# A change to a kernel

A Trainium2 kernel in Tile for eight cores. Each change is traced through the code before it is run; then its result is given, and at the end why.

## The inputs

From the reference program:

~~~python
kernel_name = 'mk_adj_resnorm_d2_adj_512_ea45e1'
~~~

The reference program's inputs, by name, type and shape, before any split over the cores:

~~~text
x: bfloat16 [3327, 512]
adj: bfloat16 [3327, 3327]
L0_gnn_W: bfloat16 [4, 512, 128]
L0_gnn_b: bfloat16 [4, 128]
L0_gnn_a_self: bfloat16 [4, 128]
L0_gnn_a_neigh: bfloat16 [4, 128]
L1_gnn_W_sa: bfloat16 [512, 512]
L1_gnn_a_sa: bfloat16 [1, 1024]
L1_gnn_W_gcnb: bfloat16 [512, 512]
L1_gnn_b_gcnb: bfloat16 [512]
L1_gnn_Wa: bfloat16 [1, 1024]
L1_gnn_ba: bfloat16 [1]
L1_gnn_Wb: bfloat16 [1, 1024]
L1_gnn_bb: bfloat16 [1]
~~~

## The kernel

This version passes the check below.

~~~python
from concourse import mybir
import concourse.bass as bass
from concourse import bass_isa
from concourse.expressions import smin
from concourse.masks import make_identity
BF = mybir.dt.bfloat16
F32 = mybir.dt.float32
ALU = mybir.AluOpType
AF = mybir.ActivationFunctionType
ET = mybir.EngineType
GROUPS = [list(range(8))]
D = 512
H = 4
NR = 416
NJ = [128, 128, 128, 32]
OFF = [0, 128, 288, 256]
POOL_SLOTS = {0, 2, 4, 6, 9, 12, 14, 17, 19, 22}
def ti(s):
    return 3 * (s % 8) + s // 8 if s < 24 else s
def input_shard_spec():
    return {}
def kernel(tc, ins, outs):
    nc = tc.nc
    with tc.manual_schedule(engines={ET.PE, ET.Activation, ET.DVE, ET.Pool, ET.SP}):
        body(tc, nc, ins, outs[0])
def body(tc, nc, ins, out):
    x, adj = ins["x"], ins["adj"]
    pid = nc.partition_id()
    q0 = pid * 128
    ra = pid * 16 + 3072
    rb = smin(pid * 16 + 3200, 3311)
    ctx = []
    def open_pool(**k):
        p = tc.tile_pool(**k)
        ctx.append(p)
        return p.__enter__()
    cst = open_pool(name="cst", bufs=1)
    pp = open_pool(name="psum", bufs=8, space=bass.MemoryType.PSUM)
    work = open_pool(name="work", bufs=2)
    ppool = open_pool(name="ppool", bufs=10)
    def bank(dt=F32):
        return pp.tile([128, 512 if dt == F32 else 1024], dt, name="bank", tag="bank")
    warm = cst.tile([128, D], BF, name="warm")
    nc.vector.memset(warm[:], 0.0)
    A3 = cst.tile([128, 3328], BF, name="A3")
    nc.vector.memset(A3[:], 0.0)
    W0 = cst.tile([128, H, 4, 128], BF, name="W0")
    nc.scalar.dma_start(out=W0[:], in_=ins["L0_gnn_W"][:, :, :].rearrange("h (p c) o -> p h c o", c=4))
    sm = cst.tile([8, 128], BF, name="sm")
    brow = cst.tile([1, 2, D], BF, name="brow")
    Xo = cst.tile([128, 4, D], BF, name="Xo")
    nc.gpsimd.memset(Xo[:, 3, :], 0.0)
    xm = x[0:3072, :].rearrange("(j q) f -> q j f", j=3)
    am = adj[0:3072, :].rearrange("(j q) f -> q j f", j=3)
    nc.sync.dma_start(out=sm[0:4, :], in_=ins["L0_gnn_a_self"][:, :])
    nc.scalar.dma_start(out=sm[4:8, :], in_=ins["L0_gnn_a_neigh"][:, :])
    nc.sync.dma_start(out=Xo[:, 0:3, :], in_=xm[bass.ds(q0, 128), :, :])
    nc.sync.dma_start(out=Xo[0:16, 3, :], in_=x[bass.ds(ra, 16), :])
    nc.sync.dma_start(out=Xo[16:32, 3, :], in_=x[bass.ds(rb, 16), :])
    Ac = [cst.tile([128, 3, 1024 if cc < 3 else 256], BF, name=f"Ac{cc}", tag=f"big{cc}") for cc in range(4)]
    def load_a(eng, cc):
        lo, w = 1024 * cc, (1024 if cc < 3 else 255)
        eng.dma_start(out=Ac[cc][:, :, 0:w], in_=am[bass.ds(q0, 128), :, lo:lo + w])
    load_a(nc.sync, 0)
    nc.sync.dma_start(out=A3[0:16, 0:3327], in_=adj[bass.ds(ra, 16), :])
    nc.sync.dma_start(out=A3[16:32, 0:3327], in_=adj[bass.ds(rb, 16), :])
    nc.scalar.dma_start(out=brow[:, 0, :], in_=ins["L0_gnn_b"][:, :].rearrange("(a h) o -> a (h o)", a=1))
    ident = cst.tile([128, 128], BF, name="ident")
    make_identity(nc, ident[:])
    ones = cst.tile([128, 128], BF, name="ones")
    nc.vector.memset(ones[:], 1.0)
    def filler(k, n=512):
        bw = bank()
        for _ in range(k):
            nc.tensor.matmul(bw[:, 0:n], lhsT=warm[:, 0:128], rhs=warm[:, 0:n], start=True, stop=True)
    filler(12)
    mhalf = cst.tile([128, 1], F32, name="mhalf")
    nc.vector.memset(mhalf[:], -0.5)
    town = cst.tile([128, 4, H], F32, name="town")
    nc.vector.memset(town[:], 0.0)
    sown = cst.tile([128, 4, H], F32, name="sown")
    nc.vector.memset(sown[:], 0.0)
    A25 = cst.tile([128, 4, 128], BF, name="A25")
    nc.gpsimd.memset(A25[:], 0.0)
    def arow(s, j):
        if s == 25:
            return A25[:, j, :]
        if j == 3:
            return A3[:, 128 * s:128 * s + 128]
        return Ac[s // 8][:, j, 128 * (s % 8):128 * (s % 8) + 128]
    aT = cst.tile([128, 8], BF, name="aT")
    b = bank(BF)
    nc.tensor.transpose(b[:, 0:8], sm[:], ident[:8, :8])
    nc.vector.tensor_copy(aT[:], b[:, 0:8])
    def wT_mm(src):
        bs = []
        for h2 in range(2):
            b = bank(BF)
            for hi in range(2):
                for c in range(4):
                    nc.tensor.transpose(b[:, 512 * hi + 128 * c:512 * hi + 128 * c + 128], src(c, 2 * h2 + hi), ident[:])
            bs.append(b)
        return bs
    def wT_ev(bs, dst, engs):
        for h2, b in enumerate(bs):
            dv = dst[:, 2 * h2:2 * h2 + 2, :].rearrange("p a b -> p (a b)")
            if engs[h2] == 0:
                nc.vector.tensor_copy(dv, b[:])
            else:
                nc.scalar.copy(dv, b[:])
    W0T = cst.tile([128, 4, D], BF, name="W0T", tag="WT")
    wT_ev(wT_mm(lambda c, h: W0[:, h, c, :]), W0T, (0, 1))
    XT = cst.tile([128, 4, NR], BF, name="XT", tag="XT")
    for c2 in range(2):
        b = bank(BF)
        bv = b[:].rearrange("p (c n) -> p c n", c=2)
        for ci in range(2):
            for j in range(4):
                nc.tensor.transpose(bv[:, ci, OFF[j]:OFF[j] + NJ[j]], Xo[:, j, (2 * c2 + ci):D:4], ident[:, :NJ[j]])
        nc.vector.tensor_copy(XT[:, 2 * c2:2 * c2 + 2, :], bv[:, :, 0:NR])
    filler(2, 384)
    b = bank()
    Wa = cst.tile([128, 4, 8], BF, name="Wa")
    bv = b[:, 0:32].rearrange("p (c k) -> p c k", c=4)
    for h in range(H):
        for c in range(4):
            nc.tensor.matmul(bv[:, c, h:8:4], lhsT=W0T[:, h, 128 * c:128 * c + 128], rhs=aT[:, h:8:4], start=True, stop=True)
    nc.vector.tensor_copy(Wa[:], bv)
    tall = cst.tile([128, 26, H], F32, name="tall")
    FA = [cst.tile([128, 8 if j < 3 else 2, 516], BF, name=f"FA{j}", tag=f"fa{j}") for j in range(4)]
    AT = cst.tile([128, 26, NR], BF, name="AT")
    abank = {}
    def build_mm(s0):
        b = bank(BF)
        bv = b[:].rearrange("p (c n) -> p c n", c=2)
        for si in range(2):
            for j in range(4):
                nc.tensor.transpose(bv[:, si, OFF[j]:OFF[j] + NJ[j]], arow(s0 + si, j), ident[:, :NJ[j]])
        abank[s0] = bv
    def build_ev(s0, eng):
        if eng == 0:
            nc.vector.tensor_copy(AT[:, s0:s0 + 2, :], abank[s0][:, :, 0:NR])
        else:
            nc.scalar.copy(AT[:, s0:s0 + 2, :], abank[s0][:, :, 0:NR])
    filler(2, 384)
    with tc.collective(replica_groups=GROUPS, shared_outs=[tall[:]] + [f[:] for f in FA], sems=5) as cc:
        sem = cc.sems
        b = bank()
        for j in range(4):
            for c in range(4):
                nc.tensor.matmul(b[:NJ[j], 8 * j:8 * j + 8], lhsT=XT[:, c, OFF[j]:OFF[j] + NJ[j]], rhs=Wa[:, c, :],
                                 start=c == 0, stop=c == 3)
        nc.vector.tensor_copy(town[:, 0:3, :], b[:, 0:24].rearrange("p (j h) -> p j h", h=8)[:, :, 4:8])
        nc.vector.tensor_copy(town[0:32, 3, :], b[0:32, 28:32])
        nc.vector.memset(Ac[1][0:1, 0, 0:2], 0.0)
        inc = cc.remote_dma_broadcast_einops(
            tall[:, 0:24, :].rearrange("p (r j) h -> p r (j h)", j=3), town[:, 0:3, :].rearrange("p j h -> p (j h)"),
            remote_sem=sem[0], repeat="R p f -> S p R f")
        inc += cc.remote_dma_broadcast_einops(tall[:, 24, :], town[0:16, 3, :], remote_sem=sem[0], repeat="R p f -> S (R p) f")
        inc += cc.remote_dma_broadcast_einops(tall[:, 25, :], town[16:32, 3, :], remote_sem=sem[0], repeat="R p f -> S (R p) f")
        nc.vector.tensor_copy(sown[:, 0:3, :], b[:, 0:24].rearrange("p (j h) -> p j h", h=8)[:, :, 0:4])
        nc.vector.tensor_copy(sown[0:32, 3, :], b[0:32, 24:28])
        wown = cst.tile([128, 4, H], F32, name="wown")
        nc.vector.tensor_scalar(wown[:], town[:], 40.0, -40.0, ALU.min, ALU.max)
        nc.scalar.activation(wown[:], wown[:], AF.Exp)
        u = cst.tile([128, H, NR], BF, name="u", tag="u")
        sB = []
        def own_s(h):
            b = bank()
            for c in range(4):
                nc.tensor.matmul(b[:, 0:NR], lhsT=Wa[:, c, h:h + 1].to_broadcast([128, 128]), rhs=XT[:, c, :], start=c == 0, stop=c == 3)
            if h < 3:
                nc.scalar.activation(u[:, h, :], b[:, 0:NR], AF.Exp, scale=0.8)
            else:
                sB.append(b)
        finc = {}
        fbank = {}
        def feats_mm(j):
            n = NJ[j]
            b = bank()
            for c in range(4):
                nc.tensor.matmul(b[:n, :], lhsT=XT[:, c, OFF[j]:OFF[j] + n], rhs=W0[:, :, c, :], start=c == 0, stop=False)
            nc.tensor.matmul(b[:n, :], lhsT=ones[0:1, 0:n], rhs=brow[:, 0, :], start=False, stop=True)
            fbank[j] = b
        def feats(j):
            n = NJ[j]
            b = fbank[j]
            f = cst.tile([128, H, 129], BF, name=f"fo{j}", tag=f"fo{j}")
            nc.vector.tensor_tensor(f[:n, :, 0:128], b[:n, :].rearrange("p (h o) -> p h o", h=H),
                                    wown[:n, j, :].unsqueeze(2).to_broadcast([n, H, 128]), ALU.mult)
            nc.vector.tensor_copy(f[:n, :, 128:129], wown[:n, j, :].unsqueeze(2))
            fs = f[:].rearrange("p h o -> p (h o)")
            if j < 3:
                finc[j] = cc.remote_dma_broadcast_einops(FA[j][:], fs, remote_sem=sem[1 + j], repeat="R p f -> S p R f")
            else:
                i0 = cc.remote_dma_broadcast_einops(FA[3][:, 0, :], fs[0:16], remote_sem=sem[4], repeat="R p f -> S (R p) f")
                i0 += cc.remote_dma_broadcast_einops(FA[3][:, 1, :], fs[16:32], remote_sem=sem[4], repeat="R p f -> S (R p) f")
                finc[3] = i0
        own_s(0)
        own_s(3)
        own_s(1)
        cc.wait_inc(sem[0], inc, acquire=[tall[:]])
        nt8 = cst.tile([128, 26, H], F32, name="nt8")
        nc.vector.tensor_scalar(nt8[:], tall[:], -0.8, None, ALU.mult)
        v = cst.tile([128, 26, H], F32, name="v")
        nc.scalar.activation(v[:], nt8[:], AF.Exp)
        own_s(2)
        build_mm(0)
        load_a(nc.sync, 1)
        build_mm(2)
        feats_mm(0)
        build_mm(4)
        feats_mm(1)
        build_mm(6)
        feats_mm(2)
        feats_mm(3)
        acc = [bank() for _ in range(4)]
        accR = bank()
        def aslice(jn, h):
            q = 4 * jn + h
            return acc[q // 3], 129 * (q % 3)
        pend = []
        done = [0, 0]
        def flush():
            for (P, f) in pend:
                for h in range(H):
                    nc.tensor.matmul(accR[32 * h:32 * h + 32, 0:129], lhsT=P[:, h, OFF[3]:OFF[3] + 32], rhs=f[:, 129 * h:129 * h + 129],
                                     start=done[1] == 0, stop=done[1] == 25, tile_position=(0, 32 * h), skip_group_check=True)
                done[1] += 1
            pend.clear()
        def mm(s, P):
            f = FA[s // 8][:, s % 8, :]
            for jn in range(3):
                for h in range(H):
                    a, o = aslice(jn, h)
                    nc.tensor.matmul(a[:, o:o + 129], lhsT=P[:, h, OFF[jn]:OFF[jn] + 128], rhs=f[:, 129 * h:129 * h + 129],
                                     start=(done[0] == 0 and o == 0), stop=done[0] == 25, skip_group_check=True)
            done[0] += 1
            pend.append((P, f))
            if done[0] in (5, 10, 15, 20, 23, 26):
                flush()
        Ps, Pts, rrs = {}, {}, {}
        due = []
        WsT = cst.tile([128, 4, D], BF, name="WsT", tag="WT")
        Wsa = cst.tile([128, 4, D], BF, name="Wsa")
        aT1 = cst.tile([128, 24], BF, name="aT1")
        V = cst.tile([128, 4, 4], BF, name="V")
        def act_r(i):
            rrs[i] = work.tile([128, NR], F32, name="rr", bufs=3)
            nc.scalar.activation(rrs[i][:], sB[0][:, 0:NR], AF.Relu, bias=tall[:, ti(i), 3:4])
        def mask(i):
            P = ppool.tile([128, H, NR], BF, name="P", tag="P")
            eng = nc.gpsimd if i in POOL_SLOTS else nc.vector
            eng.tensor_tensor(P[:], Pts.pop(i)[:], AT[:, i, :].unsqueeze(1).to_broadcast([128, H, NR]), ALU.mult)
            Ps[i] = P
            due.append((i + (4 if i in POOL_SLOTS and i < 20 else 3 if i in POOL_SLOTS else 1), i))
            due.sort()
        def step(i):
            if i % 2 == 0 and i + 8 < 26:
                build_mm(i + 8)
            Pts[i] = work.tile([128, H, NR], BF, name="Pt", tag="Pt", bufs=4)
            if i + 1 < 26:
                act_r(i + 1)
            nc.scalar.activation(Pts[i][:, 3, :], rrs.pop(i)[:], AF.Exp, scale=0.8, bias=nt8[:, ti(i), 3:4])
            if i % 2 == 1 and i >= 3 and i + 5 < 26:
                build_ev(i + 5, 0 if i in (7, 13) else 1)
            for h in range(3):
                nc.vector.tensor_scalar(Pts[i][:, h, :], u[:, h, :], v[:, ti(i), h:h + 1], None, ALU.max)
            if i > 0:
                mask(i - 1)
            if i in (1, 2, 3):
                feats(i)
            for _ in range(2):
                if i >= 5 and due and due[0][0] <= i - 1:
                    s_ = due.pop(0)[1]
                    mm(s_, Ps.pop(s_))
            if i == 20:
                wsb.append(wT_mm(lambda c, o: Wsa[:, c, 128 * o:128 * o + 128]))
            if i == 24:
                b = bank(BF)
                nc.tensor.transpose(b[:, 0:24], sm1[:], ident[:24, :24])
                nc.scalar.copy(aT1[:], b[:, 0:24])
        wsb = []
        act_r(0)
        step(0)
        build_ev(0, 0)
        feats(0)
        nc.vector.memset(Ac[2][0:1, 0, 0:2], 0.0)
        load_a(nc.sync, 2)
        load_a(nc.sync, 3)
        build_ev(2, 1)
        step(1)
        build_ev(4, 1)
        step(2)
        build_ev(6, 1)
        step(3)
        for j in range(4):
            cc.wait_inc(sem[1 + j], finc[j], acquire=[FA[j][:]])
    nc.vector.memset(Wsa[0:1, 0, 0:2], 0.0)
    nc.sync.dma_start(out=Wsa[:], in_=ins["L1_gnn_W_sa"][:, :].rearrange("(c p) f -> p c f", p=128))
    Wg = cst.tile([128, 4, D], BF, name="Wg")
    nc.sync.dma_start(out=Wg[:], in_=ins["L1_gnn_W_gcnb"][:, :].rearrange("(c p) f -> p c f", p=128))
    sm1 = cst.tile([24, 128], BF, name="sm1")
    nc.sync.dma_start(out=sm1[0:8, :], in_=ins["L1_gnn_a_sa"][:, :].rearrange("a (c p) -> (a c) p", p=128))
    nc.sync.dma_start(out=sm1[8:16, :], in_=ins["L1_gnn_Wa"][:, :].rearrange("a (c p) -> (a c) p", p=128))
    nc.sync.dma_start(out=sm1[16:24, :], in_=ins["L1_gnn_Wb"][:, :].rearrange("a (c p) -> (a c) p", p=128))
    nc.sync.dma_start(out=brow[:, 1, :], in_=ins["L1_gnn_b_gcnb"][:].rearrange("(a f) -> a f", a=1))
    bab = cst.tile([1, 2], BF, name="bab")
    nc.sync.dma_start(out=bab[:, 0:1], in_=ins["L1_gnn_ba"][:].rearrange("(a f) -> a f", a=1))
    nc.sync.dma_start(out=bab[:, 1:2], in_=ins["L1_gnn_bb"][:].rearrange("(a f) -> a f", a=1))
    flg = cst.tile([1, 1], mybir.dt.int32, name="flg")
    for i in range(4, 26):
        step(i)
        if i == 6:
            tmx = cst.tile([128, 2], F32, name="tmx")
            nc.vector.tensor_reduce(tmx[:, 0:1], tall[:].rearrange("p a b -> p (a b)"), mybir.AxisListType.X, ALU.max, apply_absolute_value=True)
            nc.vector.tensor_reduce(tmx[:, 1:2], sown[:].rearrange("p a b -> p (a b)"), mybir.AxisListType.X, ALU.max, apply_absolute_value=True)
            tmb = cst.tile([128, 2], BF, name="tmb")
            nc.vector.tensor_scalar(tmb[:], tmx[:], 40.0, None, ALU.is_gt)
        if i == 8:
            bq = bank()
            for k in range(2):
                nc.tensor.matmul(bq[0:1, 0:1], lhsT=tmb[:, k:k + 1], rhs=ones[:, 0:1], start=k == 0, stop=k == 1)
            nc.vector.tensor_copy(flg[:], bq[0:1, 0:1])
        if i == 13:
            unsafe = nc.values_load(flg[0:1, 0:1], min_val=0, max_val=256)
        if i == 23:
            tc.mark_branch_hint_location("safe")
        if i == 11:
            nc.gpsimd.tensor_copy(A25[:, 0:3, 0:112], Ac[3][:, :, 128:240])
            nc.gpsimd.tensor_copy(A25[:, 0:3, 113:128], Ac[3][:, :, 240:255])
            nc.gpsimd.tensor_copy(A25[0:32, 3, 0:112], A3[0:32, 3200:3312])
            nc.gpsimd.tensor_copy(A25[0:32, 3, 113:128], A3[0:32, 3312:3327])
    mask(25)
    wT_ev(wsb[0], WsT, (1, 1))
    for _, s in due:
        if s < 25:
            mm(s, Ps.pop(s))
    flush()
    def true_max_attention():
        sown_b = cst.tile([128, H, NR], F32, name="sown_b", tag="big0")
        top = cst.tile([128, H, NR], F32, name="top", tag="big1")
        tb = lambda q, s: q[:, ti(s), :].unsqueeze(2).to_broadcast([128, H, NR])
        b = bank()
        for h in range(H):
            for c in range(4):
                nc.tensor.matmul(b[:, 0:NR], lhsT=Wa[:, c, h:h + 1].to_broadcast([128, 128]), rhs=XT[:, c, :], start=c == 0, stop=c == 3)
            nc.scalar.copy(sown_b[:, h, :], b[:, 0:NR])
        nc.gpsimd.memset(top[:], -3e38)
        tcl = work.tile([128, 26, H], F32, name="tcl", bufs=1)
        nc.vector.tensor_scalar(tcl[:], tall[:], 40.0, -40.0, ALU.min, ALU.max)
        def rowmax(at_, t_, c_, f, st):
            z = cst.tile([128, H, NR], F32, name="fz", tag="big2")
            mk = ppool.tile([128, 2 * H, NR // 2], BF, name="fm", tag="P")[:].rearrange("p a b -> p (a b)").bitcast(F32)[:, 0:NR]
            nc.gpsimd.tensor_scalar(mk, at_, 1e10, -1e10, ALU.mult, ALU.add)
            nc.gpsimd.tensor_tensor(z[:], mk.unsqueeze(1).to_broadcast([128, H, NR]), t_, ALU.add)
            nc.vector.tensor_tensor(top[:], top[:], z[:], ALU.max)
        def every(fn, head, tail):
            head(AT[:, 24, :], tb(tall, 24), tb(tcl, 24), FA[3][:, 0, :], True)
            with tc.For_i(0, 8) as r:
                for j in range(3):
                    fn(AT[:, bass.ds(r + 8 * j, 1), :].rearrange("p a n -> p (a n)"),
                       tall[:, bass.ds(3 * r + j, 1), :].rearrange("p a h -> p (a h)").unsqueeze(2).to_broadcast([128, H, NR]),
                       tcl[:, bass.ds(3 * r + j, 1), :].rearrange("p a h -> p (a h)").unsqueeze(2).to_broadcast([128, H, NR]),
                       FA[j][:, bass.ds(r, 1), :].rearrange("p a f -> p (a f)"), False)
            tail(AT[:, 25, :], tb(tall, 25), tb(tcl, 25), FA[3][:, 1, :], False)
        every(rowmax, rowmax, rowmax)
        tmax = cst.tile([128, H, NR], F32, name="fz", tag="big2")
        nc.gpsimd.partition_all_reduce(tmax[:].rearrange("p h n -> p (h n)"), top[:].rearrange("p h n -> p (h n)"), 128, bass_isa.ReduceOp.max)
        nc.vector.tensor_tensor(top[:], tmax[:], sown_b[:], ALU.add)
        nc.vector.scalar_tensor_tensor(top[:], top[:], 0.2, top[:], ALU.mult, ALU.max)
        def weigh(at_, t_, c_, f, st, dst=None):
            z = cst.tile([128, H, NR], F32, name="fz", tag="big2")
            nc.vector.tensor_tensor(z[:], sown_b[:], t_, ALU.add)
            nc.vector.scalar_tensor_tensor(z[:], z[:], 0.2, z[:], ALU.mult, ALU.max)
            nc.vector.tensor_tensor(z[:], top[:], z[:], ALU.subtract)
            nc.scalar.activation(z[:], z[:], AF.Relu)
            nc.gpsimd.tensor_tensor(z[:], z[:], c_, ALU.add)
            P = dst if dst is not None else ppool.tile([128, H, NR], BF, name="P", tag="P")
            nc.scalar.activation(P[:], z[:], AF.Exp, scale=-1.0)
            nc.gpsimd.tensor_tensor(P[:], P[:], at_.unsqueeze(1).to_broadcast([128, H, NR]), ALU.mult)
            if dst is not None:
                return
            fc = ppool.tile([128, 2 * H, NR // 2], BF, name="fc", tag="P")[:].rearrange("p a b -> p (a b)")[:, 0:516]
            nc.scalar.copy(fc, f)
            f = fc
            for jn in range(3):
                for h in range(H):
                    a, o = aslice(jn, h)
                    nc.tensor.matmul(a[:, o:o + 129], lhsT=P[:, h, OFF[jn]:OFF[jn] + 128], rhs=f[:, 129 * h:129 * h + 129],
                                     start=(st and o == 0), stop=False, skip_group_check=True)
            for h in range(H):
                nc.tensor.matmul(accR[32 * h:32 * h + 32, 0:129], lhsT=P[:, h, OFF[3]:OFF[3] + 32], rhs=f[:, 129 * h:129 * h + 129],
                                 start=st, stop=False, tile_position=(0, 32 * h), skip_group_check=True)
        every(weigh, weigh, lambda *q: weigh(*q, dst=Ps[25]))
    with tc.If(unsafe > 0, preferred_fallthrough_block=True, label="safe"):
        true_max_attention()
    mm(25, Ps.pop(25))
    bbB = cst.tile([128, D], BF, name="bbB")
    babB = cst.tile([128, 2], F32, name="babB")
    xab = cst.tile([128, 4, 2], F32, name="xab")
    cb = bank()
    nc.tensor.matmul(cb[:, 0:D], lhsT=ones[0:1, :], rhs=brow[:, 1, :], start=True, stop=True)
    cb2 = bank()
    nc.tensor.matmul(cb2[:, 0:2], lhsT=ones[0:1, :], rhs=bab[:], start=True, stop=True)
    b = bank()
    bv = b[:, 0:8].rearrange("p (c k) -> p c k", c=4)
    for c in range(4):
        for oc in range(4):
            nc.tensor.matmul(bv[:, c, :], lhsT=WsT[:, oc, 128 * c:128 * c + 128], rhs=aT1[:, oc:8:4], start=oc == 0, stop=oc == 3)
    vbank = bv
    def ln_a(y, p, eps):
        st = work.tile([128, 6], F32, name="st")
        nc.vector.bn_stats(st[p, :], y)
        return st, y, p, eps
    def ln_b(q):
        st, y, p, eps = q
        mv = work.tile([128, 2], F32, name="mv", bufs=3)
        nc.vector.bn_aggr(mv[p, :], st[p])
        rstd = work.tile([128, 1], F32, name="rstd", bufs=3)
        ve = work.tile([128, 1], F32, name="ve")
        nc.vector.tensor_scalar(ve[p, :], mv[p, 1:2], eps, None, ALU.add)
        nc.gpsimd.tensor_tensor(rstd[p, :], ve[p, :], mhalf[p, :], ALU.pow)
        return y, p, mv, rstd
    def ln_c(q, dst):
        y, p, mv, rstd = q
        nc.vector.tensor_scalar(dst, y, mv[p, 0:1], rstd[p, :], ALU.subtract, ALU.mult)
    at = cst.tile([128, 4, D], BF, name="at")
    rzs = {}
    def norm_rz(j):
        rz = rzs[j] = work.tile([128, H], F32, name="rz", bufs=4)
        if j < 3:
            h = 0
            while h < H:
                a, o = aslice(j, h)
                k = min(H - h, 3 - o // 129)
                nc.vector.reciprocal(rz[:, h:h + k], a[:, o + 128:o + 129 * k:129])
                h += k
        else:
            nc.vector.reciprocal(rz[:, 0:1], accR[:, 128:129])
    def norm_at(j):
        rz = rzs[j]
        if j < 3:
            for h in range(H):
                a, o = aslice(j, h)
                if j == 0 and h >= 2:
                    nc.vector.tensor_scalar(at[:, j, 128 * h:128 * h + 128], a[:, o:o + 128], rz[:, h:h + 1], 0.0, ALU.mult, ALU.max)
                else:
                    nc.scalar.activation(at[:, j, 128 * h:128 * h + 128], a[:, o:o + 128], AF.Relu, scale=rz[:, h:h + 1])
        else:
            for h in range(H):
                nc.scalar.activation(at[0:32, 3, 128 * h:128 * h + 128], accR[32 * h:32 * h + 32, 0:128], AF.Relu,
                                     scale=rz[32 * h:32 * h + 32, 0:1])
    x1 = cst.tile([128, 4, D], BF, name="x1")
    nc.gpsimd.memset(x1[:, 3, :], 0.0)
    x1T = cst.tile([128, 4, NR], BF, name="x1T", tag="XT")
    XA = [cst.tile([128, 8 if j < 3 else 2, D], BF, name=f"XA{j}", tag=f"big{j}") for j in range(4)]
    HA = [cst.tile([128, 8 if j < 3 else 2, D], BF, name=f"HA{j}", tag=f"fa{j}") for j in range(4)]
    sro = cst.tile([128, 4], F32, name="sro")
    nc.gpsimd.memset(sro[:], 0.0)
    sra = cst.tile([128, 26], F32, name="sra")
    nsr = cst.tile([128, 26], F32, name="nsr")
    esr = cst.tile([128, 26], F32, name="esr")
    slB = cst.tile([128, NR], F32, name="slB", tag="sB")
    esl = cst.tile([128, NR], BF, name="esl")
    e1s = {}
    def e_act(g):
        s0, ns = 4 * g, min(4, 26 - 4 * g)
        e1s[g] = work.tile([128, H, NR], BF, name="E1", tag="Pt", bufs=4)
        for k in range(ns):
            t_ = ti(s0 + k)
            nc.scalar.activation(e1s[g][:, k, :], slB[:], AF.Exp, scale=-1.0, bias=nsr[:, t_:t_ + 1])
    with tc.collective(replica_groups=GROUPS, shared_outs=[sra[:]] + [t[:] for t in XA + HA], sems=8) as cc:
        sem = cc.sems
        xinc = {}
        def send_x(j, k=0):
            if j == 0:
                cs = slice(256 * k, 256 * k + 256)
                xinc[0, k] = cc.remote_dma_broadcast_einops(XA[0][:, :, cs], x1[:, 0, cs], remote_sem=sem[1 + 4 * k], repeat="R p f -> S p R f")
            elif j < 3:
                xinc[j] = cc.remote_dma_broadcast_einops(XA[j][:], x1[:, j, :], remote_sem=sem[1 + j], repeat="R p f -> S p R f")
            else:
                i0 = cc.remote_dma_broadcast_einops(XA[3][:, 0, :], x1[0:16, 3, :], remote_sem=sem[4], repeat="R p f -> S (R p) f")
                i0 += cc.remote_dma_broadcast_einops(XA[3][:, 1, :], x1[16:32, 3, :], remote_sem=sem[4], repeat="R p f -> S (R p) f")
                xinc[3] = i0
        bsr = bank()
        ys = {}
        def y_add(j):
            n = NJ[j]
            ys[j] = work.tile([128, D], BF, name="y", bufs=3)
            nc.vector.tensor_tensor(ys[j][:n, :], at[:n, j, :], Xo[:n, j, :], ALU.add)
        def bn(j):
            ys[j] = ln_a(ys[j][:NJ[j], :], slice(0, NJ[j]), 1e-5)
        def ag(j):
            ys[j] = ln_b(ys[j])
        def x_fin(j):
            n = NJ[j]
            ln_c(ys.pop(j), x1[:n, j, :])
            if j == 0:
                send_x(0, 0)
                send_x(0, 1)
            elif j == 1:
                send_x(1)
        def x_t(j):
            n = NJ[j]
            b = bank(BF)
            bv = b[:, 0:512].rearrange("p (c n) -> p c n", c=4)
            for c in range(4):
                nc.tensor.transpose(bv[:, c, 0:n], x1[:, j, 128 * c:128 * c + 128], ident[:, :n])
            nc.scalar.copy(x1T[:, :, OFF[j]:OFF[j] + n], bv[:, :, 0:n])
        hown, hbank, hinc = {}, {}, {}
        def h_mm(j):
            n = NJ[j]
            hbank[j] = bank()
            for c in range(4):
                if j == 3:
                    for q in range(4):
                        nc.tensor.matmul(hbank[3][32 * q:32 * q + 32, 0:128], lhsT=x1T[:, c, OFF[3]:OFF[3] + 32], rhs=Wsa[:, c, 128 * q:128 * q + 128],
                                         start=c == 0, stop=c == 3, tile_position=(0, 32 * q), skip_group_check=True)
                    continue
                nc.tensor.matmul(hbank[j][:n, :], lhsT=x1T[:, c, OFF[j]:OFF[j] + n], rhs=Wsa[:, c, :], start=c == 0, stop=c == 3)
        def h_ev(j):
            n = NJ[j]
            hown[j] = cst.tile([128, D], BF, name=f"ho{j}", tag=f"fo{j}")
            if j < 3:
                nc.scalar.copy(hown[j][:], hbank[j][:])
            else:
                for q in range(4):
                    nc.scalar.copy(hown[3][0:32, 128 * q:128 * q + 128], hbank[3][32 * q:32 * q + 32, 0:128])
        def send_h(j):
            if j < 3:
                hinc[j] = cc.remote_dma_broadcast_einops(HA[j][:], hown[j][:], remote_sem=sem[6 + j // 2], repeat="R p f -> S p R f")
            else:
                i0 = cc.remote_dma_broadcast_einops(HA[3][:, 0, :], hown[3][0:16, :], remote_sem=sem[7], repeat="R p f -> S (R p) f")
                i0 += cc.remote_dma_broadcast_einops(HA[3][:, 1, :], hown[3][16:32, :], remote_sem=sem[7], repeat="R p f -> S (R p) f")
                hinc[j] = i0
        def sr_mm(j):
            n = NJ[j]
            for c in range(4):
                nc.tensor.matmul(bsr[:n, 4 * j:4 * j + 3], lhsT=x1T[:, c, OFF[j]:OFF[j] + n], rhs=V[:, c, 1:4], start=c == 0, stop=c == 3)
        norm_rz(0)
        norm_at(0)
        norm_rz(1)
        norm_at(1)
        y_add(0)
        bn(0)
        ag(0)
        norm_rz(2)
        norm_at(2)
        norm_rz(3)
        norm_at(3)
        nc.scalar.copy(V[:, :, 0:2], vbank)
        nc.scalar.copy(V[:, :, 2:4], aT1[:].rearrange("p (k i) -> p i k", i=8)[:, 4:8, 1:3])
        nc.scalar.copy(bbB[:], cb[:, 0:D])
        nc.scalar.copy(babB[:], cb2[:, 0:2])
        filler(4)
        y_add(1)
        x_fin(0)
        bn(1)
        y_add(2)
        ag(1)
        x_t(0)
        filler(3)
        bn(2)
        x_fin(1)
        y_add(3)
        ag(2)
        x_t(1)
        sr_mm(0)
        filler(1)
        h_mm(0)
        bn(3)
        x_fin(2)
        ag(3)
        x_t(2)
        h_ev(0)
        sr_mm(1)
        h_mm(1)
        x_fin(3)
        x_t(3)
        h_ev(1)
        sr_mm(2)
        sr_mm(3)
        for k in range(2):
            cc.wait_inc(sem[1 + 4 * k], xinc[0, k], acquire=[XA[0][:, :, 256 * k:256 * k + 256]])
        accT = [bank() for _ in range(4)]
        def a_half(half):
            for s in range(8):
                for c in (2 * half, 2 * half + 1):
                    nc.tensor.matmul(accT[c][:, 0:NR], lhsT=XA[0][:, s, 128 * c:128 * c + 128], rhs=AT[:, s, :], start=s == 0, stop=False)
        nc.vector.tensor_copy(sro[:, 0:3], bsr[:, 0:12:4])
        nc.vector.tensor_copy(sro[0:32, 3:4], bsr[0:32, 12:13])
        bsv = bsr[:, 0:16].rearrange("p (j k) -> p j k", k=4)
        nc.vector.tensor_tensor(xab[:, 0:3, :], bsv[:, 0:3, 1:3], babB[:].unsqueeze(1).to_broadcast([128, 3, 2]), ALU.add)
        nc.vector.tensor_tensor(xab[0:32, 3, :], bsv[0:32, 3, 1:3], babB[0:32, :], ALU.add)
        inc = cc.remote_dma_broadcast_einops(sra[:, 0:24].rearrange("p (r j) -> p r j", j=3), sro[:, 0:3], remote_sem=sem[0], repeat="R p f -> S p R f")
        inc += cc.remote_dma_broadcast_einops(sra[:, 24:25], sro[0:16, 3:4], remote_sem=sem[0], repeat="R p f -> S (R p) f")
        inc += cc.remote_dma_broadcast_einops(sra[:, 25:26], sro[16:32, 3:4], remote_sem=sem[0], repeat="R p f -> S (R p) f")
        send_x(2)
        send_x(3)
        b = bank()
        for c in range(4):
            nc.tensor.matmul(b[:, 0:NR], lhsT=V[:, c, 0:1].to_broadcast([128, 128]), rhs=x1T[:, c, :], start=c == 0, stop=c == 3)
        a_half(0)
        h_mm(2)
        h_mm(3)
        nc.scalar.activation(esl[:], b[:, 0:NR], AF.Exp, scale=-0.01)
        nc.vector.tensor_copy(slB[:], b[:, 0:NR])
        cc.wait_inc(sem[0], inc, acquire=[sra[:]])
        nc.vector.tensor_scalar(nsr[:], sra[:], -1.0, None, ALU.mult)
        nc.scalar.activation(esr[:], sra[:], AF.Exp, scale=-0.01)
        e_act(0)
        e_act(1)
        h_ev(2)
        h_ev(3)
        for j in range(4):
            send_h(j)
        for j in range(1, 4):
            cc.wait_inc(sem[1 + j], xinc[j], acquire=[XA[j][:]])
        for k in range(2):
            cc.wait_inc(sem[6 + k], hinc[2 * k] + hinc[2 * k + 1], acquire=[HA[2 * k][:], HA[2 * k + 1][:]])
    x1d = cst.tile([128, 4, D], BF, name="x1d")
    esum = cst.tile([128, NR], F32, name="esum")
    CH = ((0, 288, (0, 1, 3)), (288, NR, (2,)))
    es, eqs = [], []
    def e_dve(g):
        s0, ns = 4 * g, min(4, 26 - 4 * g)
        E1 = e1s.pop(g)
        Eq = ppool.tile([128, H, NR], BF, name="Eq", tag="P")
        E2 = work.tile([128, H, NR], BF, name="E2", tag="Pt", bufs=4)
        for k in range(ns):
            t_ = ti(s0 + k)
            nc.vector.tensor_scalar(E2[:, k, :], esl[:], esr[:, t_:t_ + 1], None, ALU.mult)
        nc.vector.tensor_tensor(E1[:, 0:ns, :], E1[:, 0:ns, :], E2[:, 0:ns, :], ALU.min)
        nc.vector.tensor_tensor(Eq[:, 0:ns, :], E1[:, 0:ns, :], AT[:, s0:s0 + ns, :], ALU.mult)
        eqs.append(Eq)
        for k in range(ns):
            es.append(Eq[:, k, :])
            if s0 + k == 1:
                nc.gpsimd.tensor_tensor(esum[:], es[0], es[1], ALU.add)
            elif 1 < s0 + k < 16:
                nc.gpsimd.tensor_tensor(esum[:], esum[:], Eq[:, k, :], ALU.add)
    def xcol(s, c):
        return XA[s // 8][:, s % 8, 128 * c:128 * c + 128]
    tsT = cst.tile([128, 4, NR], BF, name="tsT", tag="u")
    ab = cst.tile([128, 4, 2], F32, name="ab")
    gb = cst.tile([128, 4, D], BF, name="gb")
    rden = cst.tile([128, 4], F32, name="rden")
    gbk = {}
    def gates_mm(j):
        n = NJ[j]
        ns = slice(OFF[j], OFF[j] + n)
        b = bank()
        for c in range(4):
            nc.tensor.matmul(b[:n, 0:2], lhsT=tsT[:, c, ns], rhs=aT1[:, 8 + c:24:8], start=c == 0, stop=c == 3)
        g = bank()
        for c in range(4):
            if j < 3:
                nc.tensor.matmul(g[:n, :], lhsT=tsT[:, c, ns], rhs=Wg[:, c, :], start=c == 0, stop=c == 3)
            else:
                for q in range(4):
                    nc.tensor.matmul(g[32 * q:32 * q + 32, 0:128], lhsT=tsT[:, c, ns], rhs=Wg[:, c, 128 * q:128 * q + 128],
                                     start=c == 0, stop=c == 3, tile_position=(0, 32 * q), skip_group_check=True)
        gbk[j] = b, g
    gts = {}
    def gates_ev1(j):
        n = NJ[j]
        b, g = gbk.pop(j)
        nc.vector.tensor_tensor(ab[:n, j, :], b[:n, 0:2], xab[:n, j, :], ALU.add)
        nc.scalar.activation(ab[:n, j, :], ab[:n, j, :], AF.Tanh, scale=0.5)
        gt = gts[j] = work.tile([128, D], F32, name="gt", bufs=1)
        if j < 3:
            nc.vector.tensor_tensor(gt[:n, :], g[:n, :], bbB[:n, :], ALU.add)
        else:
            for q in range(4):
                nc.vector.tensor_tensor(gt[0:32, 128 * q:128 * q + 128], g[32 * q:32 * q + 32, 0:128],
                                        bbB[32 * q:32 * q + 32, 128 * q:128 * q + 128], ALU.add)
    def gates_ev2(j):
        n = NJ[j]
        nc.vector.tensor_scalar(ab[:n, j, :], ab[:n, j, :], 0.5, 0.5, ALU.mult, ALU.add)
        nc.scalar.activation(gb[:n, j, :], gts[j][:n, :], AF.Copy, scale=ab[:n, j, 1:2])
    sp, spb = {}, {}
    spool = cst.tile([128, 12, 256], BF, name="spool", tag="A3")
    def split_prep(w):
        j, k = w
        r = slice(64 * k, 64 * k + 64)
        q = sp[w] = {}
        q["xab"] = cst.tile([128, 2], F32, name=f"sxab{j}{k}")
        q["x"] = spool[:, 6 * j + 3 * k - 6, :]
        q["ab"] = cst.tile([128, 2], F32, name=f"sab{j}{k}")
        q["gb"] = spool[:, 6 * j + 3 * k - 5, :]
        q["rd"] = cst.tile([128, 1], F32, name=f"srd{j}{k}")
        for t in range(2):
            p = slice(64 * t, 64 * t + 64)
            nc.scalar.copy(q["xab"][p, :], xab[r, j, :])
            nc.scalar.mul(q["x"][p], x1[r, j, 256 * t:256 * t + 256], 2.0)
    def split_tiles(w, fn):
        o = OFF[w[0]] + 64 * w[1]
        for t in range(2):
            fn(slice(o, o + 64), slice(64 * t, 64 * t + 64), slice(256 * t, 256 * t + 256), (0, 64 * t))
    def split_gates_mm(w):
        q = sp[w]
        j, k = w
        if k == 0:
            spb[j] = bank(), bank()
        b, g = spb[j]
        q["b"], q["d"], q["g"] = b[:, 8 * k:8 * k + 2], b[:, 8 * k + 4:8 * k + 5], g[:, 256 * k:256 * k + 256]
        for c in range(4):
            split_tiles(w, lambda ns, p, f, tp: nc.tensor.matmul(q["b"][p, 0:2], lhsT=tsT[:, c, ns], rhs=aT1[:, 8 + c:24:8], start=c == 0, stop=c == 3,
                                                                 tile_position=tp, skip_group_check=True))
        for c in range(4):
            split_tiles(w, lambda ns, p, f, tp: nc.tensor.matmul(q["g"][p], lhsT=tsT[:, c, ns], rhs=Wg[:, c, f], start=c == 0, stop=c == 3,
                                                                 tile_position=tp, skip_group_check=True))
        split_tiles(w, lambda ns, p, f, tp: nc.tensor.matmul(q["d"][p, 0:1], lhsT=esb[:, ns], rhs=ones[:, 0:1], start=True, stop=True,
                                                             tile_position=tp, skip_group_check=True))
    def split_gates_ev1(w):
        q = sp[w]
        nc.vector.tensor_tensor(q["ab"][:], q["b"], q["xab"][:], ALU.add)
        nc.scalar.activation(q["ab"][:], q["ab"][:], AF.Tanh, scale=0.5)
        gt = gts[w] = work.tile([128, D], F32, name="gt", bufs=1)
        nc.vector.tensor_tensor(gt[:, 0:256], q["g"], bbS[:], ALU.add)
        nc.vector.tensor_scalar(q["rd"][:], q["d"], 1e-5, None, ALU.add)
        nc.vector.reciprocal(q["rd"][:], q["rd"][:])
    def split_gates_ev2(w):
        q = sp[w]
        nc.vector.tensor_scalar(q["ab"][:], q["ab"][:], 0.5, 0.5, ALU.mult, ALU.add)
        nc.scalar.activation(q["gb"], gts[w][:, 0:256], AF.Copy, scale=q["ab"][:, 1:2])
        nc.vector.tensor_tensor(q["rd"][:], q["rd"][:], q["ab"][:, 0:1], ALU.mult)
    def split_e_mm(w):
        q = sp[w]
        q["e"] = bank()
        for s in range(26):
            h = HA[s // 8][:, s % 8, :]
            split_tiles(w, lambda ns, p, f, tp: nc.tensor.matmul(q["e"][p, 0:256], lhsT=es[s][:, ns], rhs=h[:, f], start=s == 0, stop=s == 25,
                                                                 tile_position=tp, skip_group_check=True))
    def split_z(w):
        q = sp[w]
        z = work.tile([128, D], F32, name="z")
        sg = q["sg"] = work.tile([128, D], BF, name="sg")
        nc.vector.scalar_tensor_tensor(z[:, 0:256], q["e"][:, 0:256], q["rd"][:], q["gb"], ALU.mult, ALU.add)
        nc.scalar.activation(sg[:, 0:256], z[:, 0:256], AF.Tanh, scale=0.5)
    def split_y(w):
        q = sp[w]
        y = work.tile([128, D], BF, name="y", bufs=3)
        st = work.tile([128, 2, 6], F32, name="st2")
        nc.vector.tensor_tensor(y[:, 0:256], q["sg"][:, 0:256], q["x"], ALU.add)
        nc.vector.bn_stats(st[:, 0, :], y[:, 0:256])
        nc.vector.tensor_copy(st[0:64, 1, :], st[64:128, 0, :])
        nc.vector.tensor_copy(st[64:128, 1, :], st[0:64, 0, :])
        q["ln"] = ln_b((st, y[:, 0:256], slice(0, 128), 4e-5))
    def split_o(w):
        q = sp[w]
        q["o"] = spool[:, 6 * w[0] + 3 * w[1] - 4, :]
        ln_c(q["ln"], q["o"])
    def rda(j):
        n = NJ[j]
        nc.vector.tensor_tensor(rden[:n, j:j + 1], rden[:n, j:j + 1], ab[:n, j, 0:1], ALU.mult)
    def den(j):
        n = NJ[j]
        b = bank()
        nc.tensor.matmul(b[:n, 0:1], lhsT=esb[:, OFF[j]:OFF[j] + n], rhs=ones[:, 0:1], start=True, stop=True)
        nc.vector.tensor_scalar(rden[:n, j:j + 1], b[:n, 0:1], 1e-5, None, ALU.add)
        nc.vector.reciprocal(rden[:n, j:j + 1], rden[:n, j:j + 1])
    bbS = cst.tile([128, 256], BF, name="bbS")
    accE = {}
    zs, lns = {}, {}
    def e_mm(j, slots):
        if j not in accE:
            accE[j] = bank()
        for s in slots:
            h = HA[s // 8][:, s % 8, :]
            if j < 3:
                nc.tensor.matmul(accE[j][:], lhsT=es[s][:, OFF[j]:OFF[j] + 128], rhs=h, start=s == 0, stop=s == 25)
            else:
                for q in range(4):
                    nc.tensor.matmul(accE[3][32 * q:32 * q + 32, 0:128], lhsT=es[s][:, OFF[3]:OFF[3] + 32], rhs=h[:, 128 * q:128 * q + 128],
                                     start=s == 0, stop=s == 25, tile_position=(0, 32 * q), skip_group_check=True)
    def o_z(j):
        n = NJ[j]
        z = work.tile([128, D], F32, name="z")
        src = accE[j]
        if j == 3:
            src = work.tile([128, D], F32, name="z")
            for q in range(4):
                nc.scalar.copy(src[0:32, 128 * q:128 * q + 128], accE[3][32 * q:32 * q + 32, 0:128])
        sg = work.tile([128, D], BF, name="sg")
        for cs in (slice(0, 256), slice(256, D)):
            nc.vector.scalar_tensor_tensor(z[:n, cs], src[:n, cs], rden[:n, j:j + 1], gb[:n, j, cs], ALU.mult, ALU.add)
            nc.scalar.activation(sg[:n, cs], z[:n, cs], AF.Tanh, scale=0.5)
        zs[j] = sg
    def o_y(j):
        n = NJ[j]
        y = work.tile([128, D], BF, name="y", bufs=3)
        st = work.tile([128, 2, 6], F32, name="st2")
        for k, cs in enumerate((slice(0, 256), slice(256, D))):
            nc.vector.tensor_tensor(y[:n, cs], zs[j][:n, cs], x1d[:n, j, cs], ALU.add)
            nc.vector.bn_stats(st[:n, k, :], y[:n, cs])
        lns[j] = ln_b((st, y[:n, :], slice(0, n), 4e-5))
    oxt = {}
    def o_c(j):
        oxt[j] = cst.tile([128, D], BF, name=f"ox{j}", tag=f"fo{j}")
        ln_c(lns[j], oxt[j][:NJ[j], :])
    def evac(dst, lo, hi, accs, engs):
        for c in range(4):
            if engs[c] == 0:
                nc.vector.tensor_copy(dst[:, c, lo:hi], accs[c][:, 0:hi - lo])
            else:
                nc.scalar.copy(dst[:, c, lo:hi], accs[c][:, 0:hi - lo])
    a_half(1)
    for s in range(8, 26):
        for c in range(4):
            nc.tensor.matmul(accT[c][:, 0:NR], lhsT=xcol(s, c), rhs=AT[:, s, :], start=False, stop=s == 25)
    for g in range(7):
        if 0 < g < 6:
            e_act(g + 1)
        e_dve(g)
    nc.scalar.mul(x1d[:, 0:2, :], x1[:, 0:2, :], 2.0)
    nc.scalar.mul(x1d[0:32, 3, :], x1[0:32, 3, :], 2.0)
    for k in range(2):
        nc.scalar.copy(bbS[64 * k:64 * k + 64, :], bbB[64 * k:64 * k + 64, 256 * k:256 * k + 256])
        split_prep((2, k))
    evac(tsT, 0, NR, accT, (1, 1, 1, 1))
    e4 = work.tile([128, H, NR], BF, name="e4", tag="Pt", bufs=4)
    nc.vector.tensor_tensor(e4[:], eqs[4][:], eqs[5][:], ALU.add)
    nc.vector.tensor_tensor(e4[:, 0:2, :], e4[:, 0:2, :], e4[:, 2:4, :], ALU.add)
    nc.vector.tensor_tensor(e4[:, 0:2, :], e4[:, 0:2, :], eqs[6][:, 0:2, :], ALU.add)
    nc.vector.tensor_tensor(e4[:, 0, :], e4[:, 0, :], e4[:, 1, :], ALU.add)
    esb = cst.tile([128, NR], BF, name="esb")
    nc.vector.tensor_tensor(esb[:], e4[:, 0, :], esum[:], ALU.add)
    OA = [cst.tile([128, 8 if j < 3 else 2, D], BF, name=f"OA{j}", tag=f"big{j}") for j in range(4)]
    OS = [OA[j][:].rearrange("p a f -> p (a f)").rearrange("p (k a f) -> p k a f", k=2, f=256) for j in (1, 2)]
    om = out[0:3072, :].rearrange("(j r p) f -> j p r f", r=8, j=3, p=128)
    with tc.collective(replica_groups=GROUPS, shared_outs=[t[:] for t in OA], sems=6) as cc:
        sem = cc.sems
        def send_o(j):
            o = oxt[j]
            if j == 1:
                for k in range(2):
                    p = slice(64 * k, 64 * k + 64)
                    i0 = cc.remote_dma_broadcast_einops(OA[1][p], o[p], remote_sem=sem[1 + k], repeat="R p f -> S p R f")
                    cc.wait_inc(sem[1 + k], i0, acquire=[OA[1][p]])
                    nc.sync.dma_start(out=om[1][p], in_=OA[1][p])
            elif j == 0:
                i0 = cc.remote_dma_broadcast_einops(OA[0][:], o[:], remote_sem=sem[0], repeat="R p f -> S p R f")
                cc.wait_inc(sem[0], i0, acquire=[OA[0][:]])
                nc.sync.dma_start(out=om[0], in_=OA[0][:])
            else:
                i0 = cc.remote_dma_broadcast_einops(OA[3][:, 0, :], o[0:16], remote_sem=sem[5], repeat="R p f -> S (R p) f")
                i0 += cc.remote_dma_broadcast_einops(OA[3][:, 1, :], o[16:32], remote_sem=sem[5], repeat="R p f -> S (R p) f")
                cc.wait_inc(sem[5], i0, acquire=[OA[3][:]])
                nc.sync.dma_start(out=out[3072:3200, :], in_=OA[3][:, 0, :])
                nc.sync.dma_start(out=out[3200:3312, :], in_=OA[3][0:112, 1, :])
                nc.sync.dma_start(out=out[3312:3327, :], in_=OA[3][113:128, 1, :])
        def send_split(w):
            j, k = w
            sm_ = sem[2 * j - 1 + k]
            oa = OS[j - 1][:, k]
            i0 = cc.remote_dma_broadcast_einops(oa, sp[w]["o"], remote_sem=sm_, repeat="R p f -> S p R f")
            cc.wait_inc(sm_, i0, acquire=[oa])
            for t in range(2):
                nc.sync.dma_start(out=om[j][64 * k:64 * k + 64, :, 256 * t:256 * t + 256], in_=oa[64 * t:64 * t + 64])
        e_mm(3, range(26))
        gates_mm(3)
        gates_mm(0)
        gates_ev1(3)
        gates_ev2(3)
        for j in (3, 0, 1):
            den(j)
        rda(3)
        o_z(3)
        e_mm(0, range(26))
        o_y(3)
        gates_ev1(0)
        o_c(3)
        send_o(3)
        gates_ev2(0)
        gates_mm(1)
        rda(0)
        o_z(0)
        e_mm(1, range(26))
        o_y(0)
        gates_ev1(1)
        o_c(0)
        send_o(0)
        gates_ev2(1)
        rda(1)
        split_gates_mm((2, 0))
        split_gates_mm((2, 1))
        o_z(1)
        o_y(1)
        split_gates_ev1((2, 0))
        o_c(1)
        send_o(1)
        split_gates_ev2((2, 0))
        split_e_mm((2, 0))
        split_gates_ev1((2, 1))
        split_z((2, 0))
        split_gates_ev2((2, 1))
        split_e_mm((2, 1))
        split_y((2, 0))
        split_o((2, 0))
        send_split((2, 0))
        split_z((2, 1))
        split_y((2, 1))
        split_o((2, 1))
        send_split((2, 1))
    for p in reversed(ctx):
        p.__exit__(None, None, None)
~~~

## The check

Each version is built for the chip and then run in the instruction-level simulator with its race detector on. The run must end, and the outputs must be finite and agree with the reference within bounds. A version can fail by a data race, a semaphore race, a deadlock, NaN or inf, wrong values, a read of memory that it has not written, or a refusal by the build. The simulator fills memory that was never written with NaN and refuses most reads of bytes that still belong to an earlier tile. Tile gives a tile its slot at its first write; tiles of one tag take their slots in the order in which the code first writes them, while other ready work may be reordered; a deadlock over slots is found when the kernel is built.

## Change 1, to the kernel above

~~~diff
--- before.py
+++ after.py
@@ -250,8 +250,13 @@
             nc.scalar.activation(rrs[i][:], sB[0][:, 0:NR], AF.Relu, bias=tall[:, ti(i), 3:4])
         def mask(i):
             P = ppool.tile([128, H, NR], BF, name="P", tag="P")
-            eng = nc.gpsimd if i in POOL_SLOTS else nc.vector
-            eng.tensor_tensor(P[:], Pts.pop(i)[:], AT[:, i, :].unsqueeze(1).to_broadcast([128, H, NR]), ALU.mult)
+            Pt, Am = Pts.pop(i), AT[:, i, :].unsqueeze(1)
+            if i >= 24:
+                nc.gpsimd.tensor_tensor(P[:, 3, :], Pt[:, 3, :], AT[:, i, :], ALU.mult)
+                nc.vector.tensor_tensor(P[:, 0:3, :], Pt[:, 0:3, :], Am.to_broadcast([128, 3, NR]), ALU.mult)
+            else:
+                eng = nc.gpsimd if i in POOL_SLOTS else nc.vector
+                eng.tensor_tensor(P[:], Pt[:], Am.to_broadcast([128, H, NR]), ALU.mult)
             Ps[i] = P
             due.append((i + (4 if i in POOL_SLOTS and i < 20 else 3 if i in POOL_SLOTS else 1), i))
             due.sort()
@@ -334,6 +339,8 @@
     mask(25)
     wT_ev(wsb[0], WsT, (1, 1))
     for _, s in due:
+        if s == 24:
+            flush()
         if s < 25:
             mm(s, Ps.pop(s))
     flush()
@@ -576,18 +583,19 @@
         h_ev(0)
         sr_mm(1)
         h_mm(1)
+        for k in range(2):
+            cc.wait_inc(sem[1 + 4 * k], xinc[0, k], acquire=[XA[0][:, :, 256 * k:256 * k + 256]])
+        accT = [bank() for _ in range(4)]
+        def a_half(half, slots):
+            for s in slots:
+                for c in (2 * half, 2 * half + 1):
+                    nc.tensor.matmul(accT[c][:, 0:NR], lhsT=XA[0][:, s, 128 * c:128 * c + 128], rhs=AT[:, s, :], start=s == 0, stop=False)
         x_fin(3)
         x_t(3)
         h_ev(1)
+        a_half(0, range(2))
         sr_mm(2)
         sr_mm(3)
-        for k in range(2):
-            cc.wait_inc(sem[1 + 4 * k], xinc[0, k], acquire=[XA[0][:, :, 256 * k:256 * k + 256]])
-        accT = [bank() for _ in range(4)]
-        def a_half(half):
-            for s in range(8):
-                for c in (2 * half, 2 * half + 1):
-                    nc.tensor.matmul(accT[c][:, 0:NR], lhsT=XA[0][:, s, 128 * c:128 * c + 128], rhs=AT[:, s, :], start=s == 0, stop=False)
         nc.vector.tensor_copy(sro[:, 0:3], bsr[:, 0:12:4])
         nc.vector.tensor_copy(sro[0:32, 3:4], bsr[0:32, 12:13])
         bsv = bsr[:, 0:16].rearrange("p (j k) -> p j k", k=4)
@@ -601,7 +609,7 @@
         b = bank()
         for c in range(4):
             nc.tensor.matmul(b[:, 0:NR], lhsT=V[:, c, 0:1].to_broadcast([128, 128]), rhs=x1T[:, c, :], start=c == 0, stop=c == 3)
-        a_half(0)
+        a_half(0, range(2, 8))
         h_mm(2)
         h_mm(3)
         nc.scalar.activation(esl[:], b[:, 0:NR], AF.Exp, scale=-0.01)
@@ -806,7 +814,7 @@
                 nc.vector.tensor_copy(dst[:, c, lo:hi], accs[c][:, 0:hi - lo])
             else:
                 nc.scalar.copy(dst[:, c, lo:hi], accs[c][:, 0:hi - lo])
-    a_half(1)
+    a_half(1, range(8))
     for s in range(8, 26):
         for c in range(4):
             nc.tensor.matmul(accT[c][:, 0:NR], lhsT=xcol(s, c), rhs=AT[:, s, :], start=False, stop=s == 25)
~~~

### Trace

**Step 1. Hunks.**
- `mask(i)`: for `i >= 24`, Pool writes `P[:, 3, :]` and DVE writes `P[:, 0:3, :]`. This touches tags "P" and "Pt" and reads `AT`.
- Tail loop: a `flush()` when `s == 24`. This touches `pend`, `done`, `accR`.
- Second collective: the waits on `sem[1]` and `sem[5]`, the `accT` list and `a_half` move above `x_fin(3)`; `a_half` gains `slots`.
- `a_half(0, range(2))` is inserted between `h_ev(1)` and `sr_mm(2)`, using tag "bank".
- Call sites become `a_half(0, range(2, 8))` and `a_half(1, range(8))`.

**Step 2. Operands of the split mask.** `Am = AT[:, i, :].unsqueeze(1)` is [128, 1, 416]. For i = 23 the else branch broadcasts it to [128, 4, 416], which is the old instruction. For i = 24, DVE has `P[:, 0:3, :]`, `Pt[:, 0:3, :]` and `Am.to_broadcast([128, 3, NR])`, all [128, 3, 416]. Pool has three [128, 416] operands. Heads 0 to 2 and head 3 cover H = 4 without overlap. All operands are bf16 in SBUF, starting at partition 0, so Pool touches no PSUM and DVE's two inputs share a quadrant. Neither form asks for anything illegal.

**Step 3. Are the inputs of the split written?** `Pts[24]` receives head 3 from the ACT `AF.Exp` and heads 0 to 2 from the DVE `ALU.max` loop, both in `step(24)`. `mask(24)` runs in `step(25)`. `Pts[25]` is filled in `step(25)`, and `mask(25)` follows the loop. `AT[:, 24:26, :]` comes from `build_ev(i + 5, ...)` at i = 19; `build_mm(24)` is issued at i = 16. The `A25` source copies are at i = 11 and thus precede it. Every byte has an earlier writer under the same name.

**Step 4. Two writers of one P tile.** Could DVE write into P's slot before its old owner is done, since Pool makes the first write? The slot is given at Pool's write. The DVE write is another access to the same tile, so it carries the same tracked dependencies on the former owner. The regions are disjoint, and `mm` reads P on PE as a tracked consumer of both writers. DVE and Pool may contend for the shared port pair; the Trainium skill's SBUF page describes that as an exclusive lock, a delay and not corruption.

Could slots run out? With ten "P" slots in turn, P(24) follows P(14). Due values: 14 is in `POOL_SLOTS`, so it is due at 18 and is consumed in step 19. Items due by 21 are 0 to 18 plus 20, twenty in all, so the `done[0] == 20` flush falls at step 22, before P(24)'s first write in step 25. P(25) follows P(15), which is due at 16 and is covered by the same flush. No cycle exists.

**Step 5. Pool order.** Before `mask(24)` on Pool is `mask(22)`, from step 23. After `mask(25)` come the If body, the memset of `x1[:, 3, :]`, the memset of `sro` and the `pow` operations. None of the two new instructions' inputs depends on later Pool work. In the unsafe branch, `weigh(*q, dst=Ps[25])` rewrites all of P(25) after these writes; Pool's portion is now an extra tracked writer before the If. That is ordinary write-after-write ordering.

**Step 6. The added flush, counted.** Remaining after `step(25)`: 22 is in `POOL_SLOTS` with i >= 20, so it is due at 25; 24 is due at 25; 25 is due at 26. Step 25 pops only values at or below 24, so 23 (due 24) goes there. The others total 23, hence `done[0] = 23` and its flush has emptied `pend`, with `done[1] = 23`.

Tail: `mm(22)` gives `done[0] = 24`, pend [22]. At s = 24, `flush()` raises `done[1]` to 24. `mm(24)` gives 25, pend [24]. s = 25 is skipped. The final `flush()` gives `done[1] = 25`. After the If, `mm(25)` makes `done[0] = 26`, and its flush runs with `done[1] == 25`, setting stop. The start flag fired only at `done[1] == 0`. Each P is added to `accR` exactly once; only one flush was added. `flush` does not modify `due`, so iteration is sound.

**Step 7. Moved waits.** `xinc[0, k]` is set in `x_fin(0)` via `send_x(0, 0)` and `send_x(0, 1)`, well before the new position. The semaphores are `sem[1]` and `sem[5]`. `send_x(1)` uses `sem[2]`, and `sem[3]`, `sem[4]`, `sem[6]`, `sem[7]`, `sem[0]` serve other transfers, so no foreign increment can satisfy these waits. The later loop `for j in range(1, 4)` waits on `sem[2]` to `sem[4]`. The meaning of each wait is the same.

Could the earlier wait close a cycle among cores? Every core issues both halves of `send_x(0)` before it reaches its own wait. Those sends need `x1[:, 0, :]`, which comes from `at`, `Xo` and the first layer norm, all earlier. Whatever engine holds the wait, only later work is delayed: `x_fin(3)`, `sr_mm(2)`, the `sra` broadcast. No peer's `x_fin(0)` needs those.

**Step 8. Reads of XA[0] by the early part.** `a_half(0, range(2))` runs s = 0, 1 with c = 0, 1, reading `XA[0][:, 0:2, 0:256]`. That is the k = 0 half; both halves are acquired above it. `AT[:, 0:2, :]` is long written and still a live tile.

**Step 9. Accumulation flags.** First trip s = 0: start on `accT[0]` and `accT[1]`, each its own bank. s = 1 adds. Then `range(2, 8)`: s = 2 to 7, start False. Slots 0 to 7 appear once. For half 1, s = 0 to 7 starts `accT[2]` and `accT[3]`. The loop 8 to 25 closes all four at s = 25. Between the two parts, `sr_mm(2)`, `sr_mm(3)` and the V product use start flags. The Trainium skill's PSUM page says first_mm clears bits only in the bank it writes. Those matmuls go to `bsr` and `b`, live tiles in other banks, so the sums in `accT[0:2]` survive.

**Step 10. Banks.** First writes now go: filler(3), x_t(1), bsr, filler(1), h0, x_t(2), h1, x_t(3), accT0, accT1, b, h2, h3, accT2, accT3. The `bank()` calls for `accT` came earlier, but slots follow first writes.

With eight slots taken in turn: accT0 follows filler(3); accT1 follows x_t(1), read by ACT already in code order; b follows bsr. Is bsr free when PE reaches b? Its last writers are `sr_mm(2)` and `sr_mm(3)`, before b on PE. Its readers are the two `sro` copies and the two `xab` adds on DVE, issued before b and needing only bsr and `babB`. DVE reaches them without b, so PE merely stalls. h2 follows filler(1), h3 follows h0, accT2 follows x_t(2), accT3 follows h1, all evacuated earlier. A free-list choice is easier still: bsr, accT0, accT1, b, h2, h3 make six live.

**Step 11. Weighing.** No fault emerges from arithmetic, slots, flags or semaphores. The riskiest new access is PE's early read of `XA[0]` in front of `sr_mm(2)`; `cc.wait_inc(sem[1 + 4 * k], xinc[0, k], ...)`, now placed above it, closes it, with the sends already issued in `x_fin(0)`. The internals of the collective wait are not printed, which leaves a small doubt. The forecast is a pass.

Verdict before the run: it passes the check (chance of passing: 91 in 100).

### Result

The version passed the check.

## Why change 1 passed

A near version read memory that it had not written, or went out of bounds:

~~~text
concourse.bass_interp.WorkerFailure: Worker process crashed during simulation: 2 (exit code 1), 4 (exit code 1), 6 (exit code 1)
Worker 2 raised RuntimeError: Attempt to read data for psum tensor bank_1576 (id: 54) accessed memory that's potentially conflicting with
- bank_1541 (line 42, id: 50)
(The other workers' errors are in this exception's `raised`, and on stderr.)
~~~

From that version to this one:

~~~diff
--- before.py
+++ after.py
@@ -594,4 +594,5 @@
         x_t(3)
         h_ev(1)
+        a_half(0, range(2))
         sr_mm(2)
         sr_mm(3)
~~~

The easiest place to break was the first matmul into `accT[0]` and `accT[1]`. `a_half` sets `start=s == 0`, so only slot 0 opens those sums. After the split, `a_half(0, range(2, 8))` never has start True. The inserted `a_half(0, range(2))` issues s = 0 and 1 for c = 0 and 1 ahead of it: each bank's first write overwrites, the rest add, and slots 0 to 7 each occur once.

The near version differs by that line alone. There the first write to these two tiles is s = 2 with `start=False`, in a bank taken from an earlier tile. Where the old written bits are set, such a matmul adds to what is there. The message says reading `bank_1576` touched memory conflicting with `bank_1541`. `bank_1576` is likely `accT[0]`, and the read the accumulate; the message names neither.

The deciding rule is the PSUM page's (first matmul with `first_mm`), and the checker's refusal of an earlier tile's bytes. On a chip that version would give wrong sums without an error, and would also lack slots 0 and 1 in those columns (not run).

The early read of `XA[0]` is safe: the moved waits name both its halves in `acquire=`, so these matmuls wait for the counts, after `x_fin(0)` sent them.

The trace in hindsight. Step 9 decided it: start at s = 0 in its own bank, then 2 to 7 adding; step 10 adds that the recycled banks were already evacuated.

Step 7 is false in "Whatever engine holds the wait, only later work is delayed: `x_fin(3)`": the wait executes nothing and holds no engine. Accesses to the acquired `XA[0]` halves wait; on PE, `sr_mm(2)` queues behind the early matmuls, but DVE's `x_fin(3)` is not held by them. Its conclusion of no cycle stands.

Step 4 is false in saying that P(15) "is covered by the same flush": `mm(15)` is the fifteenth call, so the `done[0] == 15` flush in step 17 already used that tile. Its slot is free even earlier, so the conclusion stands.

Recounted and right: twenty items by step 22, `done[0] = 23` after step 25, six live banks. Step 11's doubt about the wait's internals is answered by that rule. Steps 4 and 5 leaned on dependency tracking; the simulator pass supports this, without settling the chip.

To carry over. When an accumulation loop over slots is split into two calls, check that the call holding the start-flagged slot is still issued first for each PSUM bank, and that the ranges together cover every slot once.
